# A change to a kernel

A Trainium2 kernel in Tile. Each change is traced through the code before it is run; then its result is given, and at the end why.

## The kernel

This version passes the check below. Lines that stand in the diff are not repeated here, as marked.

~~~python
import math
from contextlib import ExitStack
import concourse.bass as bass
import concourse.tile as tile
from concourse import mybir
from concourse.masks import make_identity
from concourse._compat import with_exitstack
F32 = mybir.dt.float32
F32R = mybir.dt.float32r
F16 = mybir.dt.float16
BF16 = mybir.dt.bfloat16
I32 = mybir.dt.int32
AF = mybir.ActivationFunctionType
ALU = mybir.AluOpType
AX = mybir.AxisListType
PSUM = bass.MemoryType.PSUM
DRAM = bass.MemoryType.DRAM
@with_exitstack
def kernel_body(
    ctx: ExitStack,
    tc: tile.TileContext,
    x: bass.AP,
    cx: bass.AP,
    mask: bass.AP,
    W_src: bass.AP,
    b_src: bass.AP,
    W_tgt: bass.AP,
    b_tgt: bass.AP,
    W_out: bass.AP,
    b_out: bass.AP,
    gate_w: bass.AP,
    w_gate: bass.AP,
    w_up: bass.AP,
    w_down: bass.AP,
    sw_gate: bass.AP,
    sw_up: bass.AP,
    sw_down: bass.AP,
    out: bass.AP,
):
    nc = tc.nc
    P = 128
    B, S, D = x.shape
    CS = cx.shape[2]
    NH = 8
    HD = D // NH
    NT = S // P
    KC = CS // P
    E, _, H = w_gate.shape
    NE = E + 1
    TOPK = 8
    SCALE = 1.0 / math.sqrt(HD)
# ... lines 52 to 61 stand in the diff
    ident = const.tile([P, P], F32, name="ident")
    make_identity(nc, ident)
    lsh = const.tile([P, 1], F32, name="lsh")
    nc.vector.memset(lsh, LSH)
    def rsqrt(dst, src, n, parts=P):
        half = small.tile([P, 8], F32, tag="rs_h", name="rs_h")[:parts, :n]
        tmp = small.tile([P, 8], F32, tag="rs_t", name="rs_t")[:parts, :n]
        itm = small.tile([P, 8], I32, tag="rs_i", name="rs_i")[:parts, :n]
        nc.vector.tensor_scalar(half, src, -0.5, None, ALU.mult)
        nc.vector.tensor_scalar(itm, src.bitcast(I32), 1, None, ALU.logical_shift_right)
        nc.vector.tensor_scalar(dst.bitcast(I32), itm, -1, 0x5F3759DF, ALU.mult, ALU.add)
        for _ in range(3):
            nc.vector.tensor_tensor(tmp, dst, dst, ALU.mult)
            nc.vector.tensor_tensor(tmp, tmp, half, ALU.mult)
            nc.vector.scalar_tensor_tensor(dst, tmp, 1.5, dst, ALU.add, ALU.mult)
    def ln_stats(xb):
        st = small.tile([P, NT, 6], F32, tag="ln_st", name="ln_st")
        mv = small.tile([P, NT, 2], F32, tag="ln_mv", name="ln_mv")
        ve = small.tile([P, NT], F32, tag="ln_ve", name="ln_ve")
        rs = small.tile([P, NT], F32, tag="ln_rs", name="ln_rs")
        for c in range(NT):
            nc.vector.bn_stats(st[:, c, :], xb[:, c, :])
            nc.vector.bn_aggr(mv[:, c, :], st[:, c, :])
        nc.vector.tensor_scalar(ve, mv[:, :, 1], EPS, None, ALU.add)
        rsqrt(rs, ve, NT)
        return mv, rs
    def split(hi, lo, src, hi_eng="act", lo_eng="dve"):
        if hi_eng == "act":
            nc.scalar.copy(hi, src)
        elif hi_eng == "dve":
            nc.vector.tensor_copy(hi, src)
        else:
            nc.gpsimd.tensor_scalar(hi, src, 1.0, None, ALU.mult)
        eng = nc.vector if lo_eng == "dve" else nc.gpsimd
        eng.tensor_tensor(lo, src, hi.bitcast(F32), ALU.subtract)
    def mm3(ps, lh, ll, rh, rl, start, stop):
        nc.tensor.matmul(ps, ll, rh, start=start, stop=False)
        nc.tensor.matmul(ps, lh, rl, start=False, stop=False)
        nc.tensor.matmul(ps, lh, rh, start=False, stop=stop)
    gwh = const.tile([P, 2, E], F32R, name="gwh")
# ... lines 102 to 116 stand in the diff
        return ap.tile([P, NT, D], F32, tag="n4", name=name, bufs=2)
    xt = {}
    cxt = {}
    def load_x(b):
        xt[b] = ap.tile([P, NT, D], F32, tag="x", name=f"x{b}", bufs=3)
# ... lines 122 to 131 stand in the diff
    wth = wpool.tile([P, 2, D], F32R, name="wth")
    wtl = wpool.tile([P, 2, D], F32R, name="wtl")
    woh = wpool.tile([P, 4, D], F32R, name="woh")
    wol = wpool.tile([P, 4, D], F32R, name="wol")
    bkc = wpool.tile([P, 2], F32, name="bkc")
# ... lines 137 to 171 stand in the diff
    def transposed(name, ins, n):
        ps = misc(name)
# ... lines 174 to 227 stand in the diff
        xn = n4(f"xn{b}")
        for c in range(NT):
            nc.vector.tensor_scalar(xn[:, c, :], xb[:, c, :], mv[:, c, 0:1], rs[:, c : c + 1], ALU.subtract, ALU.mult)
        xh = ap.tile([P, 2, S], F32R, tag="xh", name=f"xh{b}")
        xl = ap.tile([P, 2, S], F32R, tag="xl", name=f"xl{b}")
# ... lines 233 to 252 stand in the diff
        nc.sync.dma_start(mb, mask[b : b + 1, :].to_broadcast([P, S]))
        ps = misc(f"q{b}{m}")
        for k in range(2):
            mm3(ps, wth[:, k, m * P : (m + 1) * P], wtl[:, k, m * P : (m + 1) * P], s["xh"][:, k, :], s["xl"][:, k, :], k == 0, k == 1)
        nc.vector.scalar_tensor_tensor(mb, ps, bqc[:, m : m + 1], mb, ALU.add, ALU.mult)
# ... lines 258 to 269 stand in the diff
        for k in range(KC):
            mm3(ps, wsh[:, k, m * P : (m + 1) * P], wsl[:, k, m * P : (m + 1) * P], s["ch"][:, k, :], s["cl"][:, k, :], k == 0, k == KC - 1)
        kh = stage(f"kh{b}{m}")
# ... lines 273 to 285 stand in the diff
        for i in range(2):
            c = 2 * g + i
            for k in range(KC):
                mm3(ps[:, i * D : (i + 1) * D], s["ch"][:, k, c * P : (c + 1) * P], s["cl"][:, k, c * P : (c + 1) * P], wsh[:, k, D : 2 * D], wsl[:, k, D : 2 * D], k == 0, k == KC - 1)
        v3 = v3s[b % 2]
        pv = ps.rearrange("p (i h d) -> p i h d", i=2, h=NH)
        cs = slice(2 * g, 2 * g + 2)
        b1 = v3[:, cs, :, 0:HD]
        b2 = v3[:, cs, :, HD + 1 : 2 * HD + 1]
        b3 = v3[:, cs, :, 2 * HD + 1 : 3 * HD + 1]
        r1 = row(f"vr{b}{g}").rearrange("p (i h d) -> p i h d", i=2, h=NH)
        nc.scalar.copy(b1, pv)
# ... lines 298 to 306 stand in the diff
                for k in range(2):
# ... lines 308 to 362 stand in the diff
        nc.vector.reciprocal(r, oc[:, :, HD : HD + 1])
        t = ap.tile([P, NT, HD], F32, tag="ot", name=f"ot{b}{h}", bufs=2)
# ... lines 365 to 550 stand in the diff
    import numpy as _np
    import concourse.bacc as _bacc
    import concourse.tile as _tile
    from concourse import mybir as _mybir
    from concourse.bass_utils import run_bass_kernel_spmd as _run
    nc = _bacc.Bacc("TRN2", target_bir_lowering=False, num_devices=1)
    arrays, args = {}, []
    for name in _INS:
        a = _np.ascontiguousarray(inputs[name])
        if a.dtype.kind in "iu":
            a = a.astype(_np.int64)
        arrays[f"in_{name}_dram"] = a
        args.append(nc.dram_tensor(f"in_{name}_dram", a.shape, _mybir.dt.from_np(a.dtype), kind="ExternalInput").ap())
    for i, (shape, dtype) in enumerate(_OUTS):
        dt = _mybir.dt.from_np(_np.dtype(dtype))
        args.append(nc.dram_tensor(f"out_{i}_dram", shape, dt, kind="ExternalOutput").ap())
    with _tile.TileContext(nc) as tc:
        kernel_body(tc, *args)
    r = _run(nc, [arrays], core_ids=[0])
    got = tuple(r.results[0][f"out_{i}_dram"] for i in range(len(_OUTS)))
    return got[0]
~~~

## The check

Each version is built for the chip and then run in the instruction-level simulator with its race detector on. The run must end, and the outputs must be finite and agree with the reference within bounds. A version can fail by a data race, a semaphore race, a deadlock, NaN or inf, wrong values, a read of memory that it has not written, or a refusal by the build. The simulator fills memory that was never written with NaN and refuses most reads of bytes that still belong to an earlier tile. Tile gives a tile its slot at its first write; tiles of one tag take their slots in the order in which the code first writes them, while other ready work may be reordered; a deadlock over slots is found when the kernel is built.

## Change 1, to the kernel above

~~~diff
--- before.py
+++ after.py
@@ -52,10 +52,10 @@
     LSH = 10.0 * math.log(2.0)
     NEG = -1.0e30
     EPS = 1e-5
-    NSLOT = 8
     VW = 97
     WN = 1536
-    FB = 1
+    LEAD = 3
+    FB = 2
     const = ctx.enter_context(tc.tile_pool(name="const", bufs=1))
     dram = ctx.enter_context(tc.tile_pool(name="dram", bufs=2, space=DRAM))
     small = ctx.enter_context(tc.tile_pool(name="small", bufs=2))
@@ -102,15 +102,13 @@
     gwl = const.tile([P, 2, E], F32R, name="gwl")
     wpool = ctx.enter_context(tc.tile_pool(name="wpool", bufs=1))
     ap = ctx.enter_context(tc.tile_pool(name="ap", bufs=1))
-    psS = ctx.enter_context(tc.tile_pool(name="psS", bufs=2, space=PSUM))
-    pso = ctx.enter_context(tc.tile_pool(name="pso", bufs=1, space=PSUM))
-    psm = ctx.enter_context(tc.tile_pool(name="psm", bufs=1, space=PSUM))
+    psm = ctx.enter_context(tc.tile_pool(name="psm", bufs=4, space=PSUM))
     psy = ctx.enter_context(tc.tile_pool(name="psy", bufs=1, space=PSUM))
     psg = ctx.enter_context(tc.tile_pool(name="psgu", bufs=1, space=PSUM))
     def misc(name):
         return psm.tile([P, 512], F32, tag="misc", name=name)
     def row(name, dt=F32, parts=P):
-        return ap.tile([P, S], dt, tag="row", name=name, bufs=4)[:parts, :]
+        return ap.tile([P, S], dt, tag="row", name=name, bufs=2)[:parts, :]
     def stage(name):
         return ap.tile([P, S], F32R, tag="stage", name=name, bufs=4)
     def n4(name):
@@ -122,10 +120,13 @@
         nc.sync.dma_start(xt[b], x[b].rearrange("(c p) d -> p c d", p=P))
     def load_ctx(b):
         t = []
-        for g in range(2):
-            th = ap.tile([P, 2, CS], F32, tag="cx", name=f"cx{b}{g}", bufs=2)
-            nc.sync.dma_start(th, cx[b, g * 256 : (g + 1) * 256, :].rearrange("(c p) f -> p c f", p=P))
-            t += [th[:, 0, :], th[:, 1, :]]
+        for c in range(NT):
+            if b == 0 and c >= 2:
+                th = ap.tile([P, CS], F32, tag="p32", name=f"cx{b}{c}", bufs=3)
+            else:
+                th = ap.tile([P, CS], F32, tag="cx", name=f"cx{b}{c}", bufs=2)
+            nc.sync.dma_start(th, cx[b, c * P : (c + 1) * P, :])
+            t.append(th)
         cxt[b] = t
     wsh = wpool.tile([P, KC, 2 * D], F32R, name="wsh")
     wsl = wpool.tile([P, KC, 2 * D], F32R, name="wsl")
@@ -137,35 +138,31 @@
     bvc = wpool.tile([P, 2], F32, name="bvc")
     bqc = wpool.tile([P, 2], F32, name="bqc")
     bob = wpool.tile([P, D], F32, name="bob")
-    mrow = dram.tile([B, S], F32, name="mrow", bufs=1)
+    kscr = dram.tile([2 * B, 67, 4, S], F32, name="kscr", bufs=1)
+    qscr = dram.tile([2 * B, 65, 4, S], F32, name="qscr", bufs=1)
     wdr = dram.tile([NE, P, WN], F32, name="wdr", bufs=1)
-    load_x(0)
-    load_ctx(0)
     wt_n = ap.tile([P, 2, D], F32, tag="x", name="wt_n", bufs=3)
     nc.sync.dma_start(wt_n, W_tgt.rearrange("(c p) f -> p c f", p=P))
+    load_x(0)
     ws_n = []
     for g in range(2):
         t = n4(f"ws_n{g}").rearrange("p c d -> p (c d)").rearrange("p (c f) -> p c f", c=2)
         nc.sync.dma_start(t, W_src[g * 256 : (g + 1) * 256, :].rearrange("(c p) f -> p c f", p=P))
         ws_n += [t[:, 0, :], t[:, 1, :]]
-    wo_n = ap.tile([P, 2, 2 * D], F32, tag="x", name="wo_n", bufs=3)
-    nc.sync.dma_start(wo_n, W_out.rearrange("(c p) f -> p c f", p=P))
+    load_ctx(0)
+    m8 = row("m8", parts=B)
+    nc.sync.dma_start(m8, mask)
     with nc.allow_non_contiguous_dma("bias columns"):
+        nc.sync.dma_start(bqc, b_tgt.rearrange("(c p) -> p c", p=P))
         nc.sync.dma_start(bkc, b_src[0:D].rearrange("(c p) -> p c", p=P))
         nc.sync.dma_start(bvc, b_src[D : 2 * D].rearrange("(c p) -> p c", p=P))
-        nc.sync.dma_start(bqc, b_tgt.rearrange("(c p) -> p c", p=P))
-    nc.sync.dma_start(bob, b_out.unsqueeze(0).to_broadcast([P, D]))
-    m8 = row("m8", parts=B)
-    nc.sync.dma_start(m8, mask)
     nc.vector.tensor_scalar(m8, m8, 0.0, NEG, ALU.is_equal, ALU.mult)
-    nc.sync.dma_start(mrow, m8)
-    gw_n = row("gw_n", parts=E)[:, :D]
-    nc.sync.dma_start(gw_n, gate_w)
-    kst = [ap.tile([99, S], F32R, name=f"kst{i}") for i in range(NSLOT)]
-    qst = [ap.tile([99, S], F32R, name=f"qst{i}") for i in range(NSLOT)]
-    for i in range(NSLOT):
-        nc.gpsimd.memset(kst[i][96:99, :].bitcast(F32), 1.0)
-        nc.gpsimd.memset(qst[i][96:99, :].bitcast(F32), 1.0)
+    o16 = row("o16", parts=16)
+    nc.gpsimd.memset(o16, 1.0)
+    for g in range(2):
+        nc.sync.dma_start(kscr[:, 64].rearrange("(b g) j s -> b g j s", g=2)[:, g], m8.unsqueeze(1).to_broadcast([B, 4, S]))
+    nc.sync.dma_start(kscr[:, 65:67].rearrange("n r j s -> n (r j) s"), o16.unsqueeze(1).to_broadcast([16, 8, S]))
+    nc.sync.dma_start(qscr[:, 64], o16.unsqueeze(1).to_broadcast([16, 4, S]))
     v3s = [ap.tile([P, NT, NH, VW], BF16, name=f"v3_{i}") for i in range(2)]
     for i in range(2):
         nc.gpsimd.memset(v3s[i][:, :, :, HD : HD + 1], 1.0)
@@ -174,54 +171,67 @@
         for i, a in enumerate(ins):
             nc.tensor.transpose(ps[:, i * P : (i + 1) * P], a, ident)
         return ps[:, :n]
-    for ic in range(2):
-        ps = transposed(f"wtT{ic}", [wt_n[:, oc, ic * P : (ic + 1) * P] for oc in range(2)], D)
-        split(wth[:, ic, :], wtl[:, ic, :], ps)
-    for ic in range(KC):
-        ps = transposed(f"wsT{ic}", [ws_n[oc][:, ic * P : (ic + 1) * P] for oc in range(4)], 2 * D)
-        split(wsh[:, ic, :], wsl[:, ic, :], ps)
-    for ic in range(4):
-        ps = transposed(f"woT{ic}", [wo_n[:, oc, ic * P : (ic + 1) * P] for oc in range(2)], D)
-        split(woh[:, ic, :], wol[:, ic, :], ps)
-    onesf = row("onesf")[:, :P]
-    nc.vector.memset(onesf, 1.0)
-    bvf = row("bvf")[:, :D]
-    bvh = stage("bvh")[:, :D]
-    bvl = stage("bvl")[:, :D]
-    for c in range(2):
-        nc.vector.tensor_scalar(bvf[:, c * P : (c + 1) * P], onesf, bvc[:, c : c + 1], None, ALU.mult)
-    split(bvh, bvl, bvf)
-    psb = misc("psb")
-    for c in range(2):
-        mm3(psb[:, :D], bvh[:, c * P : (c + 1) * P], bvl[:, c * P : (c + 1) * P], woh[:, 2 + c, :], wol[:, 2 + c, :], c == 0, c == 1)
-    nc.vector.tensor_tensor(bob, psb[:, :D], bob, ALU.add)
-    gsq = row("gsq", parts=E)[:, :D]
-    gss = small.tile([E, 1], F32, name="gss")
-    grs = small.tile([E, 1], F32, name="grs")
-    nc.vector.tensor_tensor(gsq, gw_n, gw_n, ALU.mult)
-    nc.vector.tensor_reduce(gss, gsq, AX.X, ALU.add)
-    nc.vector.tensor_scalar(gss, gss, 1e-24, None, ALU.max)
-    rsqrt(grs, gss, 1, E)
-    nc.vector.tensor_scalar(gw_n, gw_n, grs, None, ALU.mult)
-    psgw = misc("psgw")
-    for c in range(2):
-        nc.tensor.transpose(psgw[:, c * E : (c + 1) * E], gw_n[:, c * P : (c + 1) * P], ident[:E, :E])
-    split(gwh.rearrange("p c e -> p (c e)"), gwl.rearrange("p c e -> p (c e)"), psgw[:, : 2 * E])
+    def setup_qk():
+        for ic in range(2):
+            ps = transposed(f"wtT{ic}", [wt_n[:, oc, ic * P : (ic + 1) * P] for oc in range(2)], D)
+            split(wth[:, ic, :], wtl[:, ic, :], ps)
+        for ic in range(KC):
+            ps = transposed(f"wsT{ic}", [ws_n[oc][:, ic * P : (ic + 1) * P] for oc in range(4)], 2 * D)
+            split(wsh[:, ic, :], wsl[:, ic, :], ps)
+    def setup_out():
+        wo_n = ap.tile([P, 2, 2 * D], F32, tag="x", name="wo_n", bufs=3)
+        nc.sync.dma_start(wo_n, W_out.rearrange("(c p) f -> p c f", p=P))
+        nc.sync.dma_start(bob, b_out.unsqueeze(0).to_broadcast([P, D]))
+        for ic in range(4):
+            ps = transposed(f"woT{ic}", [wo_n[:, oc, ic * P : (ic + 1) * P] for oc in range(2)], D)
+            split(woh[:, ic, :], wol[:, ic, :], ps)
+        onesf = ap.tile([P, S], F32, tag="p32", name="onesf", bufs=3)[:, :P]
+        nc.vector.memset(onesf, 1.0)
+        bvf = ap.tile([P, S], F32, tag="p32", name="bvf", bufs=3)[:, :D]
+        bvh = stage("bvh")[:, :D]
+        bvl = stage("bvl")[:, :D]
+        for c in range(2):
+            nc.vector.tensor_scalar(bvf[:, c * P : (c + 1) * P], onesf, bvc[:, c : c + 1], None, ALU.mult)
+        split(bvh, bvl, bvf)
+        psb = misc("psb")
+        for c in range(2):
+            mm3(psb[:, :D], bvh[:, c * P : (c + 1) * P], bvl[:, c * P : (c + 1) * P], woh[:, 2 + c, :], wol[:, 2 + c, :], c == 0, c == 1)
+        nc.vector.tensor_tensor(bob, psb[:, :D], bob, ALU.add)
+    def setup_gate():
+        gw_n = row("gw_n", parts=E)[:, :D]
+        nc.sync.dma_start(gw_n, gate_w)
+        gsq = row("gsq", parts=E)[:, :D]
+        gss = small.tile([E, 1], F32, name="gss")
+        grs = small.tile([E, 1], F32, name="grs")
+        nc.vector.tensor_tensor(gsq, gw_n, gw_n, ALU.mult)
+        nc.vector.tensor_reduce(gss, gsq, AX.X, ALU.add)
+        nc.vector.tensor_scalar(gss, gss, 1e-24, None, ALU.max)
+        rsqrt(grs, gss, 1, E)
+        nc.vector.tensor_scalar(gw_n, gw_n, grs, None, ALU.mult)
+        psgw = misc("psgw")
+        for c in range(2):
+            nc.tensor.transpose(psgw[:, c * E : (c + 1) * E], gw_n[:, c * P : (c + 1) * P], ident[:E, :E])
+        split(gwh.rearrange("p c e -> p (c e)"), gwl.rearrange("p c e -> p (c e)"), psgw[:, : 2 * E])
     def prep_w(e):
         sg, su, sd = (w_gate[e], w_up[e], w_down[e]) if e < E else (sw_gate, sw_up, sw_down)
-        raw = row(f"raw{e}")
-        r4 = raw.rearrange("p (k j h) -> p k j h", k=2, j=2)
-        rawd = row(f"rawd{e}")[:, :D]
+        raw = ap.tile([P, 768], F32, tag="raw", name=f"raw{e}", bufs=1)
+        r4 = raw[:, 0:512].rearrange("p (k j h) -> p k j h", k=2, j=2)
         nc.sync.dma_start(r4[:, :, 0, :], sg.rearrange("(k p) h -> p k h", p=P))
         nc.sync.dma_start(r4[:, :, 1, :], su.rearrange("(k p) h -> p k h", p=P))
-        nc.sync.dma_start(rawd, sd)
+        nc.sync.dma_start(raw[:, 512:768], sd)
         w = wtile(f"wp{e}")
-        split(w[:, 0:512], w[:, 512:1024], raw)
-        split(w[:, 1024:1280], w[:, 1280:1536], rawd)
-        nc.sync.dma_start(wdr[e], w.bitcast(F32))
+        split(w[0][:, 0:512], w[0][:, 512:1024], raw[:, 0:512])
+        split(w[1][:, 0:256], w[1][:, 256:512], raw[:, 512:768])
+        nc.sync.dma_start(wdr[e, :, 0:1024], w[0].bitcast(F32))
+        nc.sync.dma_start(wdr[e, :, 1024:1536], w[1].bitcast(F32))
+        return w
     def wtile(name):
-        return ap.tile([P, WN], F32R, tag="w", name=name, bufs=3)
+        wu = ap.tile([P, 1024], F32R, tag="wu", name=name + "u", bufs=3)
+        wd = ap.tile([P, 512], F32R, tag="wd", name=name + "d", bufs=3)
+        return wu, wd
     st = {}
+    def start(b):
+        st[b] = {}
     def prep_x(b):
         xb = xt[b]
         mv, rs = ln_stats(xb)
@@ -233,20 +243,20 @@
         for k in range(2):
             ps = transposed(f"xT{b}{k}", [xn[:, c, k * P : (k + 1) * P] for c in range(NT)], S)
             split(xh[:, k, :], xl[:, k, :], ps)
-        for c in range(NT):
-            nc.gpsimd.tensor_tensor(xb[:, c, :], xb[:, c, :], bob, ALU.add)
-        st[b] = {"xh": xh, "xl": xl}
-    def prep_ctx(b):
+        st[b]["xh"], st[b]["xl"] = xh, xl
+    def prep_ctx(b, c):
         t = cxt[b]
-        ch = ap.tile([P, KC, S], F32R, tag="ch", name=f"ch{b}")
-        cl = ap.tile([P, KC, S], F32R, tag="cl", name=f"cl{b}")
-        for c in range(NT):
+        if c == 0:
+            st[b]["ch"] = ap.tile([P, KC, S], F32R, tag="ch", name=f"ch{b}")
+            st[b]["cl"] = ap.tile([P, KC, S], F32R, tag="cl", name=f"cl{b}")
+        ch, cl = st[b]["ch"], st[b]["cl"]
+        if True:
             ps = transposed(f"cT{b}{c}", [t[c][:, k * P : (k + 1) * P] for k in range(KC)], S)
             p3 = ps.rearrange("p (k s) -> p k s", k=KC)
             split(ch[:, :, c * P : (c + 1) * P], cl[:, :, c * P : (c + 1) * P], p3)
-        st[b]["ch"], st[b]["cl"] = ch, cl
-    def slot(b, h):
-        return (b * NH + h) % NSLOT
+    def stack(b, h):
+        q, k = st[b][f"pair{h // 2}"]
+        return q[:, h % 2, :], k[:, h % 2, :]
     def proj_q(b, m):
         s = st[b]
         mb = row(f"mb{b}{m}")
@@ -258,12 +268,9 @@
         qh = stage(f"qh{b}{m}")
         ql = stage(f"ql{b}{m}")
         split(qh, ql, mb, "act", "pool")
-        for j in range(4):
-            sl = slot(b, 4 * m + j)
-            r = slice(j * HD, (j + 1) * HD)
-            nc.sync.dma_start(qst[sl][0:32, :].bitcast(F32), qh[r, :].bitcast(F32))
-            nc.sync.dma_start(qst[sl][32:64, :].bitcast(F32), qh[r, :].bitcast(F32))
-            nc.sync.dma_start(qst[sl][64:96, :].bitcast(F32), ql[r, :].bitcast(F32))
+        n = 2 * b + m
+        nc.sync.dma_start(qscr[n, 0:32].rearrange("r j s -> j r s"), qh.bitcast(F32))
+        nc.sync.dma_start(qscr[n, 32:64].rearrange("r j s -> j r s"), ql.bitcast(F32))
     def proj_k(b, m):
         s = st[b]
         ps = misc(f"k{b}{m}")
@@ -273,13 +280,19 @@
         kl = stage(f"kl{b}{m}")
         nc.scalar.activation(kh, ps, AF.Identity, bias=bkc[:, m : m + 1])
         nc.vector.scalar_tensor_tensor(kl, ps, bkc[:, m : m + 1], kh.bitcast(F32), ALU.add, ALU.subtract)
-        for j in range(4):
-            sl = slot(b, 4 * m + j)
-            r = slice(j * HD, (j + 1) * HD)
-            nc.sync.dma_start(kst[sl][0:32, :].bitcast(F32), kh[r, :].bitcast(F32))
-            nc.sync.dma_start(kst[sl][32:64, :].bitcast(F32), kl[r, :].bitcast(F32))
-            nc.sync.dma_start(kst[sl][64:96, :].bitcast(F32), kh[r, :].bitcast(F32))
-            nc.sync.dma_start(kst[sl][96:97, :].bitcast(F32), mrow[b : b + 1, :])
+        n = 2 * b + m
+        nc.sync.dma_start(kscr[n, 32:64].rearrange("r j s -> j r s"), kh.bitcast(F32))
+        nc.sync.dma_start(kscr[n, 0:32].rearrange("r j s -> j r s"), kl.bitcast(F32))
+    def load_pair(b, p):
+        n = 2 * b + p // 2
+        j = slice(2 * (p % 2), 2 * (p % 2) + 2)
+        q = ap.tile([99, 2, S], F32R, tag="qst", name=f"qst{b}{p}", bufs=3)
+        nc.sync.dma_start(q[0:32].bitcast(F32), qscr[n, 0:32, j])
+        nc.sync.dma_start(q[32:97].bitcast(F32), qscr[n, :, j])
+        k = ap.tile([99, 2, S], F32R, tag="kst", name=f"kst{b}{p}", bufs=3)
+        nc.sync.dma_start(k[0:32].bitcast(F32), kscr[n, 32:64, j])
+        nc.sync.dma_start(k[32:99].bitcast(F32), kscr[n, :, j])
+        st[b][f"pair{p}"] = (q, k)
     def proj_v(b, g):
         s = st[b]
         ps = misc(f"v{b}{g}")
@@ -298,9 +311,9 @@
         nc.vector.tensor_tensor(r1, pv, b1, ALU.subtract)
         nc.vector.tensor_copy(b2, r1)
         nc.gpsimd.tensor_tensor(b3, r1, b2, ALU.subtract)
-    def out_proj(b, nm, lh, ll, wk):
+    def out_proj(b, g, nm, lh, ll, wk):
         xb = xt[b]
-        for g in range(2):
+        if True:
             ps = misc(f"{nm}{b}{g}")
             for i in range(2):
                 c = 2 * g + i
@@ -308,55 +321,58 @@
                     mm3(ps[:, i * D : (i + 1) * D], lh[k][:, c * P : (c + 1) * P], ll[k][:, c * P : (c + 1) * P], woh[:, wk + k, :], wol[:, wk + k, :], k == 0, k == 1)
             xg = xb[:, 2 * g : 2 * g + 2, :].rearrange("p c d -> p (c d)")
             nc.vector.tensor_tensor(xg, ps, xg, ALU.add)
-    def xpart(b):
+    def xpart(b, g):
         s = st[b]
-        out_proj(b, "xo", [s["xh"][:, k, :] for k in range(2)], [s["xl"][:, k, :] for k in range(2)], 0)
-    def scores_max(b, h):
-        sl = slot(b, h)
-        if h % 4 == 0:
-            st[b][f"nm{h // 4}"] = small.tile([P, NT, 4], F32, tag="nm", name=f"nm{b}{h}")
-        nm = st[b][f"nm{h // 4}"]
+        for c in range(2 * g, 2 * g + 2):
+            nc.gpsimd.tensor_tensor(xt[b][:, c, :], xt[b][:, c, :], bob, ALU.add)
+        out_proj(b, g, "xo", [s["xh"][:, k, :] for k in range(2)], [s["xl"][:, k, :] for k in range(2)], 0)
+    def scores_max(b, h, c):
+        qs, ks = stack(b, h)
+        if h % 2 == 0 and c == 0:
+            st[b]["nm", h // 2] = small.tile([P, NT, 2], F32, tag="nm", name=f"nm{b}{h}")
+        nm = st[b]["nm", h // 2]
+        ps = misc(f"s1_{b}{h}{c}")
+        nc.tensor.matmul(ps, qs[0:97, c * P : (c + 1) * P], ks[0:97, :], start=True, stop=True)
+        nc.vector.tensor_reduce(nm[:, c, h % 2 : h % 2 + 1], ps, AX.X, ALU.max, negate=True)
+    def max_rows(b, p):
+        nm = st[b]["nm", p]
+        mx = small.tile([P, NT, 2, 2], F32R, tag="mx", name=f"mx{b}{p}")
+        nc.vector.tensor_copy(mx[:, :, 0, :], nm)
+        nc.vector.tensor_tensor(mx[:, :, 1, :], nm, mx[:, :, 0, :].bitcast(F32), ALU.subtract)
+        ps = misc(f"mT{b}{p}")
         for c in range(NT):
-            ps = psS.tile([P, S], F32, tag="s", name=f"s1_{b}{h}{c}")
-            nc.tensor.matmul(ps, qst[sl][0:97, c * P : (c + 1) * P], kst[sl][0:97, :], start=True, stop=True)
-            nc.vector.tensor_reduce(nm[:, c, h % 4 : h % 4 + 1], ps, AX.X, ALU.max, negate=True)
-    def max_rows(b, g):
-        nm = st[b][f"nm{g}"]
-        mx = small.tile([P, NT, 4, 2], F32R, tag="mx", name=f"mx{b}{g}")
-        nc.vector.tensor_copy(mx[:, :, :, 0], nm)
-        nc.vector.tensor_tensor(mx[:, :, :, 1], nm, mx[:, :, :, 0].bitcast(F32), ALU.subtract)
-        ps = misc(f"mT{b}{g}")
+            nc.tensor.transpose(ps[:4, c * P : (c + 1) * P], mx[:, c].rearrange("p j h -> p (j h)").bitcast(F32), ident)
+        mt = row(f"mt{b}{p}", F32, 4)
+        nc.scalar.copy(mt.bitcast(F32R), ps[:4, :])
+        ms = dram.tile([2, 2, S], F32, tag="ms", name=f"ms{b}{p}")
+        nc.sync.dma_start(ms.rearrange("j h s -> (j h) s"), mt)
+        nc.sync.dma_start(st[b][f"pair{p}"][0][97:99].bitcast(F32), ms)
+    def probs(b, h, c):
+        qs, ks = stack(b, h)
+        ps = misc(f"s2_{b}{h}{c}")
+        nc.tensor.matmul(ps, ks[0:99, c * P : (c + 1) * P], qs[0:99, :], start=True, stop=True)
+        p32 = ap.tile([P, S], F32, tag="p32", name=f"p32_{b}{h}{c}", bufs=3)
+        ph = ap.tile([P, S], F16, tag="ph", name=f"ph_{b}{h}{c}", bufs=6)
+        pl = ap.tile([P, S], F16, tag="pl", name=f"pl_{b}{h}{c}", bufs=6)
+        nc.scalar.activation(p32, ps, AF.Exp, bias=lsh, scale=SCALE)
+        nc.scalar.activation(ph, ps, AF.Exp, bias=lsh, scale=SCALE)
+        nc.gpsimd.tensor_tensor(pl, p32, ph, ALU.subtract)
+        st[b][h, c] = (ph, pl)
+    def attend(b, h, k):
+        s = st[b]
+        if k == 0:
+            s["po"] = psm.tile([P, NT, P], F32, tag="misc", name=f"o{b}{h}")
+        po = s["po"]
+        v3 = v3s[b % 2]
+        ph, pl = s.pop((h, k))
         for c in range(NT):
-            nc.tensor.transpose(ps[:8, c * P : (c + 1) * P], mx[:, c].rearrange("p h j -> p (h j)").bitcast(F32), ident)
-        mt = row(f"mt{b}{g}", F32, 8)
-        nc.scalar.copy(mt.bitcast(F32R), ps[:8, :])
-        for j in range(4):
-            nc.sync.dma_start(qst[slot(b, 4 * g + j)][97:99, :].bitcast(F32), mt[2 * j : 2 * j + 2, :])
-    def probs(b, h):
-        sl = slot(b, h)
-        P4 = []
-        for c in range(NT):
-            ps = psS.tile([P, S], F32, tag="s", name=f"s2_{b}{h}{c}")
-            nc.tensor.matmul(ps, kst[sl][0:99, c * P : (c + 1) * P], qst[sl][0:99, :], start=True, stop=True)
-            p32 = row(f"p32_{b}{h}{c}")
-            ph = ap.tile([P, S], F16, tag="ph", name=f"ph_{b}{h}{c}", bufs=6)
-            pl = ap.tile([P, S], F16, tag="pl", name=f"pl_{b}{h}{c}", bufs=6)
-            nc.scalar.activation(p32, ps, AF.Exp, bias=lsh, scale=SCALE)
-            nc.scalar.activation(ph, ps, AF.Exp, bias=lsh, scale=SCALE)
-            nc.gpsimd.tensor_tensor(pl, p32, ph, ALU.subtract)
-            P4.append((ph, pl))
-        return P4
-    def attend(b, h, P4):
-        s = st[b]
-        v3 = v3s[b % 2]
+            nc.tensor.matmul(po[:, c, 0:VW], ph[:, c * P : (c + 1) * P], v3[:, k, h, :], start=(k == 0 and c == 0), stop=False, skip_group_check=True)
+            nc.tensor.matmul(po[:, c, 0 : 2 * HD + 1], pl[:, c * P : (c + 1) * P], v3[:, k, h, 0 : 2 * HD + 1], start=False, stop=(k == NT - 1), skip_group_check=True)
+        if k < NT - 1:
+            return
         if h == 0:
             s["on"] = n4(f"on{b}")
         on = s["on"]
-        po = pso.tile([P, NT, P], F32, tag="o", name=f"o{b}{h}")
-        for k, (ph, pl) in enumerate(P4):
-            for c in range(NT):
-                nc.tensor.matmul(po[:, c, 0:VW], ph[:, c * P : (c + 1) * P], v3[:, k, h, :], start=(k == 0 and c == 0), stop=False, skip_group_check=True)
-                nc.tensor.matmul(po[:, c, 0 : 2 * HD + 1], pl[:, c * P : (c + 1) * P], v3[:, k, h, 0 : 2 * HD + 1], start=False, stop=(k == NT - 1), skip_group_check=True)
         oc = ap.tile([P, NT, VW], F32, tag="oc", name=f"oc{b}{h}", bufs=2)
         nc.scalar.copy(oc, po[:, :, 0:VW])
         r = small.tile([P, NT, 1], F32, tag="orc", name=f"orc{b}{h}")
@@ -365,186 +381,235 @@
         nc.vector.tensor_tensor(t, oc[:, :, HD + 1 : 2 * HD + 1], oc[:, :, 2 * HD + 1 : VW], ALU.add)
         nc.vector.tensor_tensor(t, t, oc[:, :, 0:HD], ALU.add)
         nc.vector.tensor_tensor(on[:, :, h * HD : (h + 1) * HD], t, r.to_broadcast([P, NT, HD]), ALU.mult)
-    def finish(b):
+    def finish_t(b, k):
         on = st[b]["on"]
-        oh, ol = [], []
-        for k in range(2):
-            ps = transposed(f"oT{b}{k}", [on[:, c, k * P : (k + 1) * P] for c in range(NT)], S)
-            oh.append(stage(f"oh{b}{k}"))
-            ol.append(stage(f"ol{b}{k}"))
-            split(oh[k], ol[k], ps)
-        out_proj(b, "oo", oh, ol, 2)
+        ps = transposed(f"oT{b}{k}", [on[:, c, k * P : (k + 1) * P] for c in range(NT)], S)
+        oh, ol = stage(f"oh{b}{k}"), stage(f"ol{b}{k}")
+        split(oh, ol, ps)
+        st[b]["oT", k] = (oh, ol)
+    def finish_o(b, g):
+        o = [st[b]["oT", k] for k in range(2)]
+        out_proj(b, g, "oo", [o[0][0], o[1][0]], [o[0][1], o[1][1]], 2)
     fs = {}
     def ffn_prep(b):
-        xb = xt[b]
-        mv, rs = ln_stats(xb)
-        xf = n4(f"xf{b}")
-        for c in range(NT):
-            nc.vector.tensor_scalar(xf[:, c, :], xb[:, c, :], mv[:, c, 0:1], rs[:, c : c + 1], ALU.subtract, ALU.mult)
-        fh = ap.tile([P, 2, S], F32R, tag="fh", name=f"fh{b}", bufs=FB)
-        fl = ap.tile([P, 2, S], F32R, tag="fl", name=f"fl{b}", bufs=FB)
-        for k in range(2):
-            ps = transposed(f"fT{b}{k}", [xf[:, c, k * P : (k + 1) * P] for c in range(NT)], S)
-            split(fh[:, k, :], fl[:, k, :], ps)
-        ss = small.tile([P, NT], F32, tag="ss", name=f"ss{b}")
-        rn = small.tile([P, NT], F32, tag="rn", name=f"rn{b}")
-        nc.vector.tensor_tensor(ss, rs, rs, ALU.mult)
-        nc.vector.scalar_tensor_tensor(ss, ss, float(D), mv[:, :, 1], ALU.mult, ALU.mult)
-        nc.vector.tensor_scalar(ss, ss, 1e-24, None, ALU.max)
-        rsqrt(rn, ss, NT)
-        lg = misc(f"lg{b}")[:, : NT * E].rearrange("p (c e) -> p c e", c=NT)
-        for c in range(NT):
+        d = {}
+        def norm():
+            xb = xt[b]
+            d["mv"], d["rs"] = ln_stats(xb)
+            d["xf"] = n4(f"xf{b}")
+            for c in range(NT):
+                nc.vector.tensor_scalar(d["xf"][:, c, :], xb[:, c, :], d["mv"][:, c, 0:1], d["rs"][:, c : c + 1], ALU.subtract, ALU.mult)
+        def trans(k):
+            if k == 0:
+                d["fh"] = ap.tile([P, 2, S], F32R, tag="fh", name=f"fh{b}", bufs=FB)
+                d["fl"] = ap.tile([P, 2, S], F32R, tag="fl", name=f"fl{b}", bufs=FB)
+            ps = transposed(f"fT{b}{k}", [d["xf"][:, c, k * P : (k + 1) * P] for c in range(NT)], S)
+            split(d["fh"][:, k, :], d["fl"][:, k, :], ps)
+        def xnorm():
+            ss = small.tile([P, NT], F32, tag="ss", name=f"ss{b}")
+            d["rn"] = small.tile([P, NT], F32, tag="rn", name=f"rn{b}")
+            nc.vector.tensor_tensor(ss, d["rs"], d["rs"], ALU.mult)
+            nc.vector.scalar_tensor_tensor(ss, ss, float(D), d["mv"][:, :, 1], ALU.mult, ALU.mult)
+            nc.vector.tensor_scalar(ss, ss, 1e-24, None, ALU.max)
+            rsqrt(d["rn"], ss, NT)
+        def logits():
+            lt = misc(f"lt{b}")
             for k in range(2):
-                mm3(lg[:, c, :], fh[:, k, c * P : (c + 1) * P], fl[:, k, c * P : (c + 1) * P], gwh[:, k, :], gwl[:, k, :], k == 0, k == 1)
-        sc = small.tile([P, NT, E], F32, tag="sc", name=f"sc{b}")
-        nc.vector.tensor_tensor(sc, lg, rn.unsqueeze(2).to_broadcast([P, NT, E]), ALU.mult)
-        nc.scalar.activation(sc, sc, AF.Tanh, scale=0.5)
-        nc.vector.tensor_scalar(sc, sc, 0.5, 0.5, ALU.mult, ALU.add)
-        t8 = small.tile([P, NT, TOPK], F32, tag="t8", name=f"t8{b}")
-        rep = small.tile([P, NT, E], F32, tag="rep", name=f"rep{b}")
-        for c in range(NT):
-            nc.vector.max(t8[:, c, :], sc[:, c, :])
-            nc.vector.match_replace(rep[:, c, :], t8[:, c, :], sc[:, c, :], 0.0)
-        sm = small.tile([P, NT], F32, tag="sm", name=f"sm{b}")
-        nc.vector.tensor_reduce(sm, t8, AX.X, ALU.add)
-        nc.vector.tensor_scalar(sm, sm, 2.0, None, ALU.mult)
-        nc.vector.reciprocal(sm, sm)
-        nc.vector.tensor_tensor(sc, sc, rep, ALU.subtract)
-        nc.vector.tensor_tensor(sc, sc, sm.unsqueeze(2).to_broadcast([P, NT, E]), ALU.mult)
-        pc = misc(f"gT{b}")
-        for c in range(NT):
-            nc.tensor.transpose(pc[:E, c * P : (c + 1) * P], sc[:, c, :], ident)
-        ct = row(f"ct{b}", parts=E)
-        nc.scalar.copy(ct, pc[:E, :])
-        cd = dram.tile([E, S], F32, tag="cd", name=f"cd{b}")
-        nc.sync.dma_start(cd, ct)
-        fs[b] = [fh, fl, cd, None, None]
-    def up(b, e):
-        fh, fl, cd = fs[b][:3]
-        w = wtile(f"w{b}_{e}")
-        nc.sync.dma_start(w.bitcast(F32), wdr[e])
+                mm3(lt[:E, :], gwh[:, k, :], gwl[:, k, :], d["fh"][:, k, :], d["fl"][:, k, :], k == 0, k == 1)
+            ls = row(f"ls{b}", parts=E)
+            nc.scalar.copy(ls, lt[:E, :])
+            d["ls"] = ls
+        def route():
+            lg = misc(f"lg{b}")[:, : NT * E].rearrange("p (c e) -> p c e", c=NT)
+            for c in range(NT):
+                nc.tensor.transpose(lg[:, c, :], d["ls"][:, c * P : (c + 1) * P], ident[:E, :E])
+            sc = small.tile([P, NT, E], F32, tag="sc", name=f"sc{b}")
+            d["sc"] = sc
+            nc.vector.tensor_tensor(sc, lg, d["rn"].unsqueeze(2).to_broadcast([P, NT, E]), ALU.mult)
+            nc.scalar.activation(sc, sc, AF.Tanh, scale=0.5)
+            nc.vector.tensor_scalar(sc, sc, 0.5, 0.5, ALU.mult, ALU.add)
+            t8 = small.tile([P, NT, TOPK], F32, tag="t8", name=f"t8{b}")
+            rep = small.tile([P, NT, E], F32, tag="rep", name=f"rep{b}")
+            for c in range(NT):
+                nc.vector.max(t8[:, c, :], sc[:, c, :])
+                nc.vector.match_replace(rep[:, c, :], t8[:, c, :], sc[:, c, :], 0.0)
+            sm = small.tile([P, NT], F32, tag="sm", name=f"sm{b}")
+            nc.vector.tensor_reduce(sm, t8, AX.X, ALU.add)
+            nc.vector.tensor_scalar(sm, sm, 2.0, None, ALU.mult)
+            nc.vector.reciprocal(sm, sm)
+            nc.vector.tensor_tensor(sc, sc, rep, ALU.subtract)
+            nc.vector.tensor_tensor(sc, sc, sm.unsqueeze(2).to_broadcast([P, NT, E]), ALU.mult)
+        def spread():
+            pc = misc(f"gT{b}")
+            for c in range(NT):
+                nc.tensor.transpose(pc[:E, c * P : (c + 1) * P], d["sc"][:, c, :], ident)
+            ct = row(f"ct{b}", parts=E)
+            nc.scalar.copy(ct, pc[:E, :])
+            cd = dram.tile([E, S], F32, tag="cd", name=f"cd{b}")
+            nc.sync.dma_start(cd, ct)
+            fs[b] = [d["fh"], d["fl"], cd, None, None, {}]
+        return [norm, lambda: trans(0), lambda: trans(1), logits, xnorm, route, spread]
+    order = [E] + list(range(E))
+    def up_g(b, e):
+        f = fs[b]
+        fh, fl, cd = f[:3]
+        if b == 0:
+            w = prep_w(e)
+        else:
+            w = wtile(f"w{b}_{e}")
+            nc.scalar.dma_start(w[0].bitcast(F32), wdr[e, :, 0:1024])
+            nc.scalar.dma_start(w[1].bitcast(F32), wdr[e, :, 1024:1536])
+        cb = None
         if e < E:
             cb = ap.tile([P, S], F32, tag="cb", name=f"cb{b}_{e}", bufs=3)
             nc.sync.dma_start(cb, cd[e : e + 1, :].to_broadcast([P, S]))
         g = psg.tile([P, S], F32, tag="g", name=f"g{b}_{e}")
-        u = psg.tile([P, S], F32, tag="u", name=f"u{b}_{e}")
-        for j, ps in ((0, g), (1, u)):
-            for k in range(2):
-                o = (2 * k + j) * H
-                mm3(ps, w[:, o : o + H], w[:, 512 + o : 512 + o + H], fh[:, k, :], fl[:, k, :], k == 0, k == 1)
-        a = ap.tile([P, S], F32, tag="act", name=f"act{b}_{e}", bufs=3)
+        for k in range(2):
+            o = 2 * k * H
+            mm3(g, w[0][:, o : o + H], w[0][:, 512 + o : 512 + o + H], fh[:, k, :], fl[:, k, :], k == 0, k == 1)
+        a = ap.tile([P, S], F32, tag="act", name=f"act{b}_{e}", bufs=2)
         nc.scalar.activation(a, g, AF.Tanh, scale=0.5)
         nc.vector.scalar_tensor_tensor(a, a, 1.0, g, ALU.add, ALU.mult)
         if e < E:
             nc.gpsimd.tensor_tensor(a, a, cb, ALU.mult)
+        f[4] = (w, a)
+    def up_u(b, e):
+        f = fs[b]
+        fh, fl = f[:2]
+        w, a = f[4]
+        u = psg.tile([P, S], F32, tag="u", name=f"u{b}_{e}")
+        for k in range(2):
+            o = (2 * k + 1) * H
+            mm3(u, w[0][:, o : o + H], w[0][:, 512 + o : 512 + o + H], fh[:, k, :], fl[:, k, :], k == 0, k == 1)
+        if e < E:
             nc.vector.tensor_tensor(a, u, a, ALU.mult)
         else:
             nc.vector.scalar_tensor_tensor(a, a, 0.5, u, ALU.mult, ALU.mult)
         hh = ap.tile([P, S], F32R, tag="hh", name=f"hh{b}_{e}", bufs=2)
         hl = ap.tile([P, S], F32R, tag="hl", name=f"hl{b}_{e}", bufs=2)
         split(hh, hl, a, "act", "dve")
-        return w, hh, hl
-    def down(b, e, w, hh, hl):
-        y = fs[b][3]
-        for c in range(NT):
+        f[5][e] = (w, hh, hl)
+    def down(b, e, q):
+        f = fs[b]
+        if e == order[0] and q == 0:
+            f[3] = psy.tile([P, NT, D], F32, tag="y", name=f"y{b}")
+        y = f[3]
+        w, hh, hl = f[5][e]
+        for c in range(2 * q, 2 * q + 2):
             cs = slice(c * P, (c + 1) * P)
             o = y[:, c, :]
-            nc.tensor.matmul(o, hl[:, cs], w[:, 1024:1280], start=(e == 0 and c % 2 == 0), stop=False, skip_group_check=True)
-            nc.tensor.matmul(o, hh[:, cs], w[:, 1280:1536], start=False, stop=False, skip_group_check=True)
-            nc.tensor.matmul(o, hh[:, cs], w[:, 1024:1280], start=False, stop=(e == NE - 1), skip_group_check=True)
-    def expert(b, e):
-        f = fs[b]
-        if e == 0:
-            f[3] = psy.tile([P, NT, D], F32, tag="y", name=f"y{b}")
-        cur = (b, e, *up(b, e))
-        if f[4] is not None:
-            down(*f[4])
-        f[4] = cur
-        if e == NE - 1:
-            down(*cur)
+            nc.tensor.matmul(o, hl[:, cs], w[1][:, 0:256], start=(e == order[0] and c % 2 == 0), stop=False, skip_group_check=True)
+            nc.tensor.matmul(o, hh[:, cs], w[1][:, 256:512], start=False, stop=False, skip_group_check=True)
+            nc.tensor.matmul(o, hh[:, cs], w[1][:, 0:256], start=False, stop=(e == order[-1]), skip_group_check=True)
+        if e == order[-1]:
             xb = xt[b]
-            for c in range(0, NT, 2):
-                nc.vector.tensor_tensor(xb[:, c : c + 2, :], f[3][:, c : c + 2, :], xb[:, c : c + 2, :], ALU.add)
-            nc.sync.dma_start(out[b].rearrange("(c p) d -> p c d", p=P), xb)
-    units = [(b, e) for b in range(B) for e in range(NE)]
-    done = [0]
-    def experts(n, last):
+            nc.vector.tensor_tensor(xb[:, 2 * q : 2 * q + 2, :], y[:, 2 * q : 2 * q + 2, :], xb[:, 2 * q : 2 * q + 2, :], ALU.add)
+            if q == 1:
+                nc.sync.dma_start(out[b].rearrange("(c p) d -> p c d", p=P), xb)
+    seq = [(b, e) for b in range(B) for e in order]
+    pos = [0]
+    def ffn_units(n, flush=False):
+        us = []
         for _ in range(n):
-            if done[0] < len(units) and units[done[0]][0] <= last:
-                expert(*units[done[0]])
-                done[0] += 1
+            i = pos[0]
+            if i >= len(seq):
+                break
+            us.append(lambda t=seq[i]: up_g(*t))
+            us.append(lambda t=seq[i]: up_u(*t))
+            if seq[i][1] != order[0]:
+                us.append(lambda t=seq[i - 1]: down(*t, 0))
+                us.append(lambda t=seq[i - 1]: down(*t, 1))
+            pos[0] += 1
+            if seq[i][1] == order[-1]:
+                us.append(lambda t=seq[i]: down(*t, 0))
+                us.append(lambda t=seq[i]: down(*t, 1))
+        return us
+    def merge(*lists):
+        m = []
+        for n, l in enumerate(lists):
+            m += [((i + 0.5) / len(l), n, i, f) for i, f in enumerate(l)]
+        for *_, f in sorted(m, key=lambda t: t[:3]):
+            f()
+    N = B * NH
+    def attn_units(i):
+        b, h = divmod(i, NH)
+        nb = b + 1
+        us = []
+        j = i + LEAD
+        for c in range(NT):
+            if i < N:
+                us.append(lambda c=c: probs(b, h, c))
+            if j < N:
+                us.append(lambda c=c: scores_max(j // NH, j % NH, c))
+            if 0 < i <= N:
+                us.append(lambda c=c: attend(*divmod(i - 1, NH), c))
+        if j < N and j % 2 == 1:
+            us.append(lambda: max_rows(j // NH, j % NH // 2))
+        return us
+    def side_units(i):
+        b, h = divmod(i, NH)
+        nb = b + 1
+        us = []
+        if i % 2 == 0 and LEAD < i + 4 < N:
+            us.append(lambda: load_pair((i + 4) // NH, (i + 4) % NH // 2))
+        if b > 0:
+            if h == 0:
+                us += [lambda: finish_t(b - 1, 0), lambda: finish_t(b - 1, 1)]
+                us += [lambda: finish_o(b - 1, 0), lambda: finish_o(b - 1, 1)]
+            elif h == 1:
+                us += ffn_prep(b - 1)
+        if nb < B:
+            if h == 2:
+                us += [lambda: start(nb), lambda: load_x(nb)]
+                us += [lambda c=c: prep_ctx(nb, c) for c in range(2)]
+                us += [lambda: prep_x(nb)]
+            elif h == 3:
+                us += [lambda c=c: prep_ctx(nb, c) for c in range(2, 4)]
+                us += [lambda: proj_k(nb, 0), lambda: proj_q(nb, 0)]
+                if nb + 1 < B:
+                    us.append(lambda: load_ctx(nb + 1))
+            elif h == 5:
+                us += [lambda: proj_k(nb, 1), lambda: proj_q(nb, 1)]
+            elif h == 6:
+                us += [lambda: proj_v(nb, 0), lambda: proj_v(nb, 1)]
+            elif h == 7:
+                us += [lambda: xpart(nb, 0), lambda: xpart(nb, 1)]
+        return us
+    start(0)
+    setup_qk()
     prep_x(0)
-    prep_ctx(0)
+    for c in range(NT):
+        prep_ctx(0, c)
     proj_q(0, 0)
     proj_k(0, 0)
+    load_pair(0, 0)
+    load_pair(0, 1)
+    proj_q(0, 1)
+    proj_k(0, 1)
+    load_pair(0, 2)
     proj_v(0, 0)
+    for c in range(NT):
+        scores_max(0, 0, c)
     proj_v(0, 1)
-    load_x(1)
+    for c in range(NT):
+        scores_max(0, 1, c)
+    max_rows(0, 0)
     load_ctx(1)
-    xpart(0)
-    for h in range(4):
-        scores_max(0, h)
-    max_rows(0, 0)
-    pend = None
-    we = 0
-    for b in range(B):
-        nb = b + 1 < B
-        for h in range(NH):
-            if h == 0:
-                proj_q(b, 1)
-                proj_k(b, 1)
-            cur = (b, h, probs(b, h))
-            if pend is not None:
-                attend(*pend)
-            pend = cur
-            if h == 0:
-                if b > 0:
-                    finish(b - 1)
-                    if b > 1:
-                        experts(NE, b - 2)
-                    ffn_prep(b - 1)
-            elif h == 1:
-                scores_max(b, 4)
-                scores_max(b, 5)
-            elif h == 2:
-                scores_max(b, 6)
-                scores_max(b, 7)
-                max_rows(b, 1)
-            if nb:
-                if h == 2:
-                    st[b + 1] = {}
-                    prep_x(b + 1)
-                elif h == 3:
-                    prep_ctx(b + 1)
-                    if b + 2 < B:
-                        load_x(b + 2)
-                        load_ctx(b + 2)
-                elif h == 4:
-                    proj_q(b + 1, 0)
-                    proj_k(b + 1, 0)
-                elif h == 5:
-                    proj_v(b + 1, 0)
-                    scores_max(b + 1, 0)
-                    scores_max(b + 1, 1)
-                elif h == 6:
-                    scores_max(b + 1, 2)
-                    scores_max(b + 1, 3)
-                    max_rows(b + 1, 0)
-                    proj_v(b + 1, 1)
-                elif h == 7:
-                    xpart(b + 1)
-            if b == 0:
-                for _ in range(3 if h == 0 else 2):
-                    if we < NE:
-                        prep_w(we)
-                        we += 1
-            else:
-                experts(3 if h == 1 else 2, b - 1)
-    attend(*pend)
-    finish(B - 1)
-    experts(NE, B - 2)
-    ffn_prep(B - 1)
-    experts(NE, B - 1)
+    for c in range(NT):
+        scores_max(0, 2, c)
+    for i in range(N + 2):
+        b, h = divmod(i, NH)
+        if i < NH + 2:
+            fu = {0: [setup_out], 1: [lambda: xpart(0, 0), lambda: xpart(0, 1)], 5: [setup_gate]}.get(i, [])
+        else:
+            fu = ffn_units(3 if h == 4 else 2)
+        a, d = attn_units(i), side_units(i)
+        if h == 0 and i > 0:
+            merge(a, fu[: len(fu) // 2])
+            merge(d, fu[len(fu) // 2 :])
+        else:
+            merge(a, d, fu)
+    merge(ffn_units(len(seq)))
 _INS = ['x', 'ctx_2048', 'mask_BxS2_fk1', 'L0_xattn_W_src', 'L0_xattn_b_src', 'L0_xattn_W_tgt', 'L0_xattn_b_tgt', 'L0_xattn_W_out', 'L0_xattn_b_out', 'L0_ffn_gate_w', 'L0_ffn_w_gate', 'L0_ffn_w_up', 'L0_ffn_w_down', 'L0_ffn_sw_gate', 'L0_ffn_sw_up', 'L0_ffn_sw_down']
 _OUTS = [((8, 512, 256), 'float32')]
 def kernel(**inputs):
~~~

### Trace

1. Hunks in order.
- `NSLOT` goes, `LEAD = 3` comes, `FB` becomes 2.
- PSUM pools become `psm` (4), `psy`, `psg`; tag `row` has 2 buffers.
- `load_ctx` uses four [P, CS] tiles (tag `cx`, two of batch 0's on `p32`).
- DRAM gets `kscr` and `qscr`, with mask and ones rows; the 16 `kst`/`qst` tiles go.
- Setup moves into functions; `prep_w` uses `raw`, `wu`, `wd`.
- `proj_q`/`proj_k` write DRAM; `load_pair` reads it into 3-buffer tags `qst`, `kst`.
- `scores_max`, `max_rows`, `probs`, `attend`, `finish` become units; `po` moves to tag `misc`.
- The FFN is split into units with `order = [E] + ...`; the driver merges lists.

2. PSUM: `misc` is 4 banks, `y` is 4·256·4 = 4096 bytes, 2 banks, and `g` and `u` take 2. The total is 8, which exactly fits.

3. SBUF, change per partition: pair tiles 6·4 KiB against 16·2 KiB, −8; `row` −4; `p32` +6; `raw` +3; `fh`/`fl` +8; `act` −2; `cx` −4. `wu`+`wd` is 18 KiB as before. The net is −1 KiB, so space does not grow.

4. Do the stacked rows still pair up? `q[0:32]` takes `qscr` 0:32 (qh); `q[32:97]` takes rows 0:65, so 32..63 are qh, 64..95 ql, 96 ones. `k[0:32]` takes `kscr` 32:64 (kh); `k[32:99]` takes 0:67: kl, kh, mask at 96, ones at 97 and 98. The product is kh·qh + kl·qh + kh·ql + mask, as before. Rows 97:99 of q come from `ms`; `mx` is (j, h), the transpose gives row 2j+h, and `ms` is [2, 2, S] as j, h. This matches.

5. Who writes the scratch before `load_pair`? Row 64 of `kscr` is written for n = 2b+g by two DMAs over g; rows 65:67 and `qscr` row 64 come from `o16`. Those are in setup. `proj_q(0,0)` and `proj_k(0,0)` precede `load_pair(0, 0)`. For nb, projection m=0 is at h=3 and pair 0 loads at h=4; m=1 is at h=5 and pair 2 loads at i = 8nb. These are DRAM pool tiles, so Tile orders the accesses.

6. The projection writes go to a [4, 32, S] view from a [128, S] tile. Row p = 32j + r maps to (j, r) in walking order, and both hold 65536 elements. The printed lines do not show whether the builder requires equal shapes; by element order the data is right.

7. Are three pair slots enough? At even i, `probs(i)` uses pair i/2, `scores_max(i+3)` uses i/2+1, and the load fetches i/2+2. The slot it takes is pair i/2−1's, last read by `probs(i-1)`, emitted earlier. At odd i, head i+3 needs pair (i+3)/2, loaded at i−1. At i=0, `scores_max(0,3)` and then `max_rows` fill pair 1 before `probs` at i=2. Pair 0's rows are filled in the prologue. At i=58 pair 31 loads (heads 62, 63); at i=60 the guard stops it.

8. Does `po` in `misc` block the others? It spans four `attend` units within one i while other `misc` tiles live inside a single unit each, so three banks rotate. Its `start` at k=0, c=0 clears the whole bank's bits, and later slices overwrite on first touch, as the Trainium skill's PSUM page states. Other tiles are in other banks.

9. `ph`/`pl`: before `probs(i,0)` four are live, then five, then `attend` frees one. Six suffice.

10. `cx` has 2 buffers but `load_ctx(1)` emits four loads in the prologue. Does the third block the sync queue? Its slot frees at `prep_ctx(1, 0)` at i=2, later in code. Tile picks the slot at first write, and other ready work may go ahead, so the later loads on sync are not held behind an unready DMA. The transposes of tile 0 do not need tile 2. Within the tag the order is 0, 1, 2, 3, the same as the readers' order. No cycle appears. Batch 0 uses `cx` for c<2 and `p32` for the rest, both free then.

11. Tag `x`, 3 buffers: `wt_n`, x0, `wo_n`, x1 (i=2), x2 (i=10), x3 (i=18). x2 needs a free slot: `wo_n` is done at i=0. x3 needs x0 finished. The y accumulation has 17 experts if E is 16: i=10..17 gives 2·7+3 = 17, so x0 is stored at i=17, before i=18. A 16-wide `E` fits the schedule; the `E` value itself is in the left-out inputs. The passing code's loads gave x0 a similar span, so slots come from a free pool.

12. `fh` of batch b+1 is written at i = 8b+17, while batch b's last experts read theirs; `FB = 2` covers it. `cd` is a DRAM pool tile, so Tile orders its accesses.

13. `row` with 2: `ls` is held from `logits` to `route` at h=1, where i is odd, so j is even and no `mt` comes; `ct` follows. `gw_n` and `gsq` live in one function. `stage` with 4: `finish_t` twice takes all four at h=0, where no projection runs, and both `finish_o` follow. `n4` with 2: `xf`, `on`, `xn` follow each other with at most two live.

14. Single-buffer `xh` is last read by `xpart(nb)` at h=7 (i=1 for batch 0) and rewritten at h=2. `ch` is last read at h=6. `v3s[nb % 2]` is written at h=6, after its old reader at h=0. `bob` is ready at i=0 before `xpart(0, g)`.

15. FFN: `start=(e == order[0] and c % 2 == 0)` clears each of y's two banks once, the shared expert being first, and c=1, c=3 then overwrite. `up_u` follows `up_g` and `down` follows one expert later; `merge` keeps list order. `hh`/`hl` have two live, `w` two of three. `wdr` is written during batch 0 and read from batch 1. Batch 7: i=64 finishes, i=65 preps, and the last `merge` drains the rest.

16. Engines: `logits` writes `lt[:E]` with 512 columns, one bank; gpsimd touches only SBUF tiles; each vector op has at most one PSUM input.

17. Weighing: no fault was followed to a failure. The riskiest access is the third `cx` load, closed by the slot being given at first write with other work free to pass; next is the reshaped scratch write, whose element order is right. The forecast is a pass, with leftover doubt over slots and the DMA shapes.

Verdict before the run: it passes the check (chance of passing: 77 in 100).

### Result

The version passed the check.

## Why change 1 passed

A near version deadlocked:

~~~text
DeadlockException: Deadlock detected!
Tile xh1_788 (needed by I-795, InstTensorCopy from kernel.py::90) is waiting for a slot of tag 'xh' of pool 'ap' (bufs=1); all of that tag's slots are held by xh0_203.
Tile x3_3944 (needed by I-3945, InstDMACopy from kernel.py::120) is waiting for a slot of tag 'x' of pool 'ap' (bufs=3); all of that tag's slots are held by x0_102, x1_643, x2_1948.
Tile cx22_972 (needed by I-973, InstDMACopy from kernel.py::128) is waiting for a slot of tag 'cx' of pool 'ap' (bufs=2); all of that tag's slots are held by cx20_968, cx21_970.
[cut]
~~~

From that version to this one:

~~~diff
--- before.py
+++ after.py
@@ -601,5 +601,5 @@
         b, h = divmod(i, NH)
         if i < NH + 2:
-            fu = {2: [setup_out], 3: [lambda: xpart(0, 0), lambda: xpart(0, 1)], 5: [setup_gate]}.get(i, [])
+            fu = {0: [setup_out], 1: [lambda: xpart(0, 0), lambda: xpart(0, 1)], 5: [setup_gate]}.get(i, [])
         else:
             fu = ffn_units(3 if h == 4 else 2)
~~~

The single-buffer tag `xh` is the first wait that the near version's message lists. `xh0` is last read by `xpart(0, g)`. `xh1` is first written by the `split` in `prep_x(1)`, which `side_units` emits at i=2. This version runs `setup_out` at i=0 and both `xpart(0, ...)` units at i=1, so every reader of `xh0` stands ahead of that write.

The near version had `setup_out` at i=2 and `xpart` at i=3. Its message shows the result: `xh1_788` waits for tag `xh`, held by `xh0_203`. The printed lines do not show the closing leg. Likely it runs through tag `misc`: the `xT1` transposes keep their banks until `split` can write `xh1`, and `proj_q(1, 0)` at i=3 needs `xh1` too, so `xpart`'s `misc` tiles can sit behind them in first-write order. The waits of `x3_3944` and `cx22_972` belong to later batches and are likely consequences.

The rule comes from the description of Tile under "The check": slots are given at first write, in code order within a tag. The message shows a wait of that kind. A holder whose last reader comes after the next tile's first write risks a cycle through another tag.

The build found the deadlock, so no program of the near version reached a chip. This version on a chip: not run.

The trace in hindsight. The forecast was right. Step 14 decided it: `xpart` at i=1 for batch 0 precedes the `xh` rewrite at h=2. Step 17 nevertheless ranked the third `cx` load as riskiest. 

Step 7 is false at i=0: "The slot it takes is pair i/2−1's". No pair −1 exists. The prologue already calls `load_pair(0, 2)`, and the guard `LEAD < i + 4 < N` (3 < 4 < 64) loads it again. The prologue copy has no reader, so its slot can free once written.

Step 11 rested on a guess that E is 16, and step 6 left the DMA shape rule open. The pass settles that the build accepts those DMAs and finds no slot cycle in `x` or `cx`.

To carry over. When setup work moves into a software-pipelined loop, check for each single-buffer tag that the old tile's last reader stands in the code ahead of the first write of the new tile, prologue batch included.
